# A change to a kernel

A Trainium2 kernel in raw Bass. Each change is traced through the code before it is run; then its result is given, and at the end why.

## The inputs

The reference program's inputs, by name, type and shape:

~~~text
x: float32 [16, 128, 256]
ctx_2048: float32 [16, 128, 256]
pos_BxS2: int32 [16, 128]
itok_BxS_4096_4607: int32 [16, 128]
L0_attn_wq: float32 [256, 256]
L0_attn_bq: float32 [256]
L0_attn_wk: float32 [256, 256]
L0_attn_bk: float32 [256]
L0_attn_wv: float32 [256, 256]
L0_attn_bv: float32 [256]
L0_attn_wo: float32 [256, 256]
L0_attn_bo: float32 [256]
L0_xattn_ssm_kernel: float32 [16, 256]
L0_xattn_D: float32 [16]
L0_ffn_gate_w: float32 [8, 256]
L0_ffn_w13: float32 [8, 512, 256]
L0_ffn_w2: float32 [8, 256, 256]
L0_ffn_sw1: float32 [256, 256]
L0_ffn_sw2: float32 [256, 256]
L0_ffn_sw3: float32 [256, 256]
L0_ffn_expert_bias: float32 [8]
L1_attn_Wq: float32 [256, 256]
L1_attn_Wk: float32 [256, 256]
L1_attn_Wv: float32 [256, 256]
L1_attn_Wo: float32 [256, 256]
L1_xattn_Wq: float32 [2048, 256]
L1_xattn_Wk: float32 [512, 256]
L1_xattn_Wv: float32 [512, 256]
L1_xattn_Wo: float32 [256, 2048]
L1_xattn_q_norm_w: float32 [128]
L1_xattn_k_norm_w: float32 [128]
L1_ffn_gate_w: float32 [16, 256]
L1_ffn_expert_gate_up: float32 [16, 352, 256]
L1_ffn_expert_down: float32 [16, 256, 176]
L1_ffn_shared_gate_up: float32 [1408, 256]
L1_ffn_shared_down: float32 [256, 704]
L1_ffn_shared_gate_vec: float32 [1, 256]
~~~

## The kernel

This version passes the check below. Parts that the changes do not touch are left out, as marked.

~~~python
from contextlib import ExitStack
import numpy as np
import concourse.bass as bass
from concourse import mybir
F32 = mybir.dt.float32
BF16 = mybir.dt.bfloat16
I32 = mybir.dt.int32
U32 = mybir.dt.uint32
ALU = mybir.AluOpType
ACT = mybir.ActivationFunctionType
AX = mybir.AxisListType
P = 128
NB = 16
D = 256
KC = D // P
NH = 16
LN_EPS = 1e-5
class Chain:
    def __init__(self, eng, sem, per, first=0):
        self.eng, self.sem, self.per, self.first = eng, sem, per, first
    def start(self, rnd):
        self.base, self.n = self.first + rnd * self.per, 0
    def link(self, ins):
        self.n += 1
        ins.then_inc(self.sem, 1)
        self.eng.wait_ge(self.sem, self.base + self.n)
    def end(self):
        assert self.n == self.per, (self.n, self.per)
class Loads:
    def __init__(self, nc, ctx, name, parts, room=None, behind=None):
        self.behind = behind
        self.sem = ctx.enter_context(nc.semaphore(name + "_loaded"))
# ... lines 33 to 69 left out
def periods(eng, period, first=1, last=2):
# ... lines 71 to 83 left out
def stage_semaphores(nc, ctx, prefix):
    made = []
    def sem(name):
        made.append(nc.alloc_semaphore(prefix + "_" + name))
        return made[-1]
# ... lines 89 to 95 left out
def bcast(ap, n):
    return ap.unsqueeze(2).to_broadcast([ap.shape[0], ap.shape[1], n])
# ... lines 98 to 102 left out
class ZeroRows:
    def __init__(self, nc, ctx, name, dram, rows, n):
        self.sem = ctx.enter_context(nc.semaphore(name + "_zeroed"))
        self.rows, self.n, self.total = rows, n, 16 * n
        self.dram = dram.rearrange("(n p r) d -> n p (r d)", p=P, n=n)
    def fetch(self, eng):
        for i in range(self.n):
            eng.dma_start(self.dram[i], self.rows).then_inc(self.sem, 16)
class Sorted:
    def __init__(self, sb, E, K, tiles):
        self.E, self.K, self.T = E, K, tiles
# ... lines 114 to 117 left out
        self.slot_u = sb("slot_u", [P, K, NB], U32)
# ... lines 119 to 125 left out
    def mark(self, nc, link, iota, idxf):
        E, K, four = self.E, self.K, [P, self.K, NB, self.E]
# ... lines 128 to 140 left out
    def place(self, nc, link, ps_rank, ps_count):
        E, K, cum = self.E, self.K, self.cum
# ... lines 143 to 154 left out
    def experts(self, nc, link, number):
        E, T = self.E, self.T
# ... lines 157 to 165 left out
    link(nc.vector.tensor_reduce(amax, v, AX.X, ALU.max, apply_absolute_value=True))
# ... lines 167 to 176 left out
def attention_stage(nc, g, name, w, biases, causal, to_conv, ahead, mxw=None):
    HD = D // NH
    X, ident = g["X"], g["ident"]
    with ExitStack() as ctx:
        sb = lambda n, s, dt=F32: ctx.enter_context(nc.sbuf_tensor(f"{name}_{n}", s, dt))
        sem = stage_semaphores(nc, ctx, name)
        ps = lambda n, s: ctx.enter_context(nc.psum_tensor(f"{name}_{n}", s, F32))
# ... lines 184 to 186 left out
        xs = sb("xs", [P, D])
# ... lines 188 to 195 left out
        sums = [sb(f"sums{u}", [P, NH]) for u in range(2)]
# ... lines 197 to 211 left out
        xs_in = sem("xs_in")
# ... lines 213 to 223 left out
        if mxw:
            mx_dram, mxq = mxw
# ... lines 226 to 232 left out
        with nc.Block() as block:
            @block.sync
            def _(sp):
                def row(b):
                    sp.wait_ge(xT_done, b)
                    sp.dma_start(xs[:], X[:, b, :]).then_inc(xs_in, 16)
                def weights(i, u):
                    if not isinstance(i, int):
                        sp.wait_ge(wq_ready, i - 1)
                    sp.dma_start(wv[u][:].rearrange("p n k -> p (n k)"),
                                 mx_dram[bass.ds(i, 1)].rearrange("a p k -> p (a k)")).then_inc(wv_in[u], 16)
# ... lines 244 to 260 left out
            def _(pe):
                pe.wait_ge(w.sem, w.total)
                pe.wait_ge(zeros_set, 1)
                def x_transposed(b):
                    pe.wait_ge(xs_in, 16 * b + 16)
# ... lines 266 to 285 left out
                def scores(b):
# ... lines 287 to 292 left out
                    for c in range(KC):
                        for r in range(4):
                            rows = slice(32 * r, 32 * r + 32)
# ... lines 296 to 305 left out
                def values(b, u, c):
                    if c == 0:
                        pe.wait_ge(v_in, b + 1)
                        if to_conv:
                            pe.wait_ge(nT_in, count(b - 1))
                        pe.wait_ge(y_read, b)
                    pe.wait_ge(pT_in, b * PG + 3 + c)
                    for e in range(2):
                        for t in range(4):
                            h = 8 * c + 2 * t + e
                            m = nc.tensor.matmul(ps_o[32 * t:32 * t + 32, 0, c, :], vz[u][:, h, :], probT[:, h, :],
                                                 start=e == 0, stop=e == 1)
                    if c == KC - 1:
                        m.then_inc(pv_done, 1)
# ... lines 320 to 332 left out
                def result_transposed(b, u):
                    pe.wait_ge(xn_ready, b + 1)
                    pe.wait_ge(nT_in, b)
                    pe.wait_ge(y_read, min(b + 2, NB) if isinstance(b, int) else b + 2)
# ... lines 337 to 339 left out
                def period(k, u, has):
                    if has(0):
                        scores(k)
                    if has(1):
                        x_transposed(k + 1)
                    if has(-1):
                        probs_transposed(k - 1, 0)
                        probs_transposed(k - 1, 1)
                    if has(-3) and to_conv:
                        result_transposed(k - 3, 1 - u)
                    if has(-1):
                        probs_transposed(k - 1, 2)
                        probs_transposed(k - 1, 3)
                        values(k - 1, 1 - u, 0)
                    if has(1):
                        project(k + 1)
                    if has(-1):
                        values(k - 1, 1 - u, 1)
                        sums_transposed(k - 1)
                    if has(1):
                        project_values(k + 1)
                    if has(-1):
                        output(k - 1)
# ... lines 363 to 367 left out
            def _(act):
# ... lines 369 to 407 left out
                def period(k, u, has):
                    if has(1):
                        x_in(k + 1)
                    if has(-1):
                        probs_in(k - 1, 0)
                        probs_in(k - 1, 1)
                    if has(-3) and to_conv:
                        result_in(k - 3)
                    if has(-1):
                        probs_in(k - 1, 2)
                        probs_in(k - 1, 3)
                    if has(0):
                        exps(k, u, 0)
                        exps(k, u, 1)
                    if has(1):
                        queries(k + 1)
                    if has(-1):
                        sums_in(k - 1)
                    if has(0):
                        exps(k, u, 2)
                        exps(k, u, 3)
# ... lines 429 to 432 left out
            def _(dve):
# ... lines 434 to 474 left out
                def reciprocals(b, u):
                    dve.wait_ge(p_ready, PG * b + PG)
                    dve.wait_ge(spread_ready, b)
                    nc.vector.reciprocal(rec[:], sums[u][:]).then_inc(rec_ready, 1)
# ... lines 479 to 509 left out
                def period(k, u, has):
                    quantise = mxw and (not isinstance(k, int) or 2 <= k < NB - 2)
                    if has(-1):
                        reciprocals(k - 1, 1 - u)
                    if has(0):
                        row_max(k)
                    if quantise:
                        weight_scales(k - 2, u)
                    if has(1):
                        keys(k + 1)
                    if has(-1):
                        divide(k - 1)
                    if has(1):
                        values_in(k + 1, 1 - u)
                    if quantise:
                        weights_rounded(k - 2, u)
                    if has(-1):
                        result(k - 1, 1 - u)
# ... lines 528 to 531 left out
            def _(pool):
# ... lines 533 to 537 left out
                def weights_scaled(i, u):
                    pool.wait_ge(winv_ready, i + 1)
                    nc.gpsimd.tensor_tensor(wv[u][:], wv[u][:], bcast(winv[u][:, :], BL), ALU.mult).then_inc(wscaled, 1)
                def weights_out(i, u):
                    pool.wait_ge(wrounded, i + 1)
                    nc.gpsimd.tensor_tensor(mxq[:, bass.ds(i, 1), :].rearrange("p a (n k) -> p (a n) k", k=BL), wv[u][:],
                                            bcast(wscale[u][:, :], BL), ALU.mult).then_inc(wq_ready, 1)
                def period(k, u, has):
                    quantise = mxw and (not isinstance(k, int) or 2 <= k < NB - 2)
                    if has(-1):
                        spread_reciprocals(k - 1)
                    if quantise:
                        weights_scaled(k - 2, u)
                        weights_out(k - 2, u)
                    if has(-1):
                        pool.wait_ge(ve_ready, k)
                        nc.gpsimd.tensor_tensor(rstd[:, 0:1], ve[:, 0:1], g["mhalf"][:, 0:1], ALU.pow).then_inc(rstd_ready, 1)
                periods(pool, period, *span)
def conv_stage(nc, g, w, th):
    H, I = 16, 8
    N = I * I * NB
    X, ident, QT, xT, gate = g["X"], g["ident"], g["QT"], g["xT"], w["gate"]
    with ExitStack() as ctx:
        sb = lambda n, s, dt=F32: ctx.enter_context(nc.sbuf_tensor(f"conv_{n}", s, dt))
        sem = stage_semaphores(nc, ctx, "conv")
# ... lines 563 to 582 left out
        with nc.Block() as block:
# ... lines 584 to 640 left out
            def _(act):
                act.wait_ge(w.sem, w.total)
                def head_pair(k):
                    for u in range(2):
                        h = 2 * k + u
                        act.wait_ge(y_done, count(h - 1))
                        nc.scalar.copy(toep[u][:], toeps[:, bass.ds(h, 1), :].rearrange("p a (c l) -> p (a c) l", c=2)).then_inc(toep_ready, 1)
# ... lines 648 to 687 left out
RHD = 128
MXE, MXK = 8, 2
MXTILES = 40
assert MXTILES * P >= NB * P * MXK + MXE * (P - 1) - P + 1
def mx_limits(nc, link, v, amax, least, most):
    link(nc.vector.tensor_reduce(amax, v, AX.X, ALU.max, apply_absolute_value=True))
    link(nc.vector.tensor_scalar(amax.bitcast(I32), amax.bitcast(I32), EXPONENT, None, ALU.bitwise_and))
    nc.vector.tensor_scalar(most, amax, 2.0 ** -118, 1.75, ALU.max, ALU.mult)
    return nc.vector.tensor_scalar(least, amax, 2.0 ** -118, ROUND * 2.0 ** -14, ALU.max, ALU.mult)
def mx_magic(nc, link, v, least, m):
    link(nc.vector.tensor_scalar(m.bitcast(I32), v.bitcast(I32), EXPONENT, None, ALU.bitwise_and))
    return nc.vector.scalar_tensor_tensor(m, m, ROUND, bcast(least, MXBL), ALU.mult, ALU.max)
def mx_clip(nc, link, out, v, most):
# ... lines 701 to 710 stand in the diff
    with ExitStack() as ctx:
        sb = lambda n, s, dt=F32: ctx.enter_context(nc.sbuf_tensor(f"mx_{n}", s, dt))
        bank = [ctx.enter_context(nc.psum_tensor(f"mx_bank{i}", [P, 512], F32)) for i in (0, 1, 4, 5, 6, 7)]
        bank16 = [ctx.enter_context(nc.psum_tensor(f"mx_half{i}", [P, 8, P], BF16)) for i in range(2)]
        sem = stage_semaphores(nc, ctx, "mx")
        sw13, sw2, ebias = w["sw13"], w["sw2"], w["ebias"]
        xT = g["xT"]
        acc = xT.rearrange("p b c s -> p b (c s)")
        sc, ch8 = sb("sc", [P, NB, E]), sb("ch8", [P, NB, E])
        m8, idx, idxf = sb("m8", [P, NB, 8]), sb("idx", [P, NB, 8], U32), sb("idxf", [P, NB, 8])
# ... lines 721 to 727 stand in the diff
        amax, xleast, xmost = sb("amax", [P, NX]), sb("xleast", [P, NX]), sb("xmost", [P, NX])
# ... lines 729 to 741 stand in the diff
        ps_t = bank[0][:, 0:F].rearrange("p (c s) -> p c s", c=F // P)
        ps_sy = bank[1][:, 0:D]
        ps_h = [bank[i] for i in (4, 5, 0, 1)]
# ... lines 745 to 747 left out
            sem("mask_ready"), sem("topn_ready"), sem("rank_done"), sem("slots_ready"), sem("map_ready"), sem("dve_route"))
        wt_done, wt_in, angles_in, angles_ready, trig_steps = (
            sem("wt_done"), sem("wt_in"), sem("angles_in"), sem("angles_ready"), sem("trig_steps"))
# ... lines 751 to 756 stand in the diff
            sem("hm_ready"), sem("hr_ready"), sem("hq_ready"), sem("dve_h"), sem("dve_clip"))
        qh_done, qh_in, y_done, y_in = sem("qh_done"), sem("qh_in"), sem("y_done"), sem("y_in")
        got_in = [sem(f"got_in{i}") for i in range(DEPTH)]
        sums, ve_ready, rstd_ready, x_out, dback, fence = (
            sem("sums"), sem("ve_ready"), sem("rstd_ready"), sem("x_out"), sem("dve_back"), sem("fence"))
        blocks = lambda a: a.rearrange("p t (n k) -> p (t n) k", k=MXBL)
        def groups(period, eng, lead, lag):
            def peeled(k):
                period(k // 2, k % 2, lambda i: 0 <= k + i < G)
            for k in range(-lead, 4):
                peeled(k)
            with eng.Fori(2, G // 2 - 1) as j:
                for u in range(2):
                    period(j, u, lambda i: True)
            for k in range(G - 2, G + lag):
                peeled(k)
        with nc.Block() as block:
# ... lines 774 to 779 stand in the diff
                    loads.fetch(sp)
# ... lines 781 to 795 stand in the diff
                    pe.wait_ge(wt_in, count(i - 1))
                    for t in range(WROWS):
                        for kc in range(KC):
# ... lines 799 to 827 left out
                def tokens_transposed(k):
                    u = k % 2
                    pe.wait_ge(xs_in[u], 16 * (k // 2) + 16)
# ... lines 831 to 834 left out
                    m.then_inc(xe_done, 1)
                def group_up(k, e):
                    pe.wait_ge(xe_in, k + 1)
                    for t in range(T):
                        pe.wait_ge(h_ready, count(T * (k - 1) + t + 1))
# ... lines 840 to 851 left out
                def group_down(k, e):
                    pe.wait_ge(qh_in, k + 1)
                    for t in range(T):
                        if t % 2 == 0:
                            pe.wait_ge(y_in, count(2 * (k - 1) + t // 2 + 1))
# ... lines 857 to 878 left out
                pe.wait_ge(sh_ready, FIRST)
                pe.wait_ge(acc_ready, FIRST)
                all_groups()
                pe.wait_ge(h_ready, MXTILES)
                shared_rows(FIRST, NB)
            @block.scalar
            def _(act):
# ... lines 886 to 893 left out
                def shared_silu(r):
                    act.wait_ge(up_done, r + 1)
                    act.wait_ge(sh_ready, count(r - 1))
                    nc.scalar.activation(sls[r % 2][:], ps_h[r % 2][:, 0:F], ACT.Silu).then_inc(ssilu, 1)
# ... lines 898 to 901 left out
                def weighted(i):
                    act.wait_ge(topn_ready, 1)
                    act.wait_ge(xq_ready, count(i - 1))
# ... lines 905 to 909 left out
                def period(j, u, has):
                    k = 2 * j + u
                    if has(1):
                        act.wait_ge(xe_done, k + 2)
                        if has(-1):
                            act.wait_ge(h_done, T * k)
                        nc.scalar.copy(xeT[1 - u].rearrange("p t c s -> p (t c) s"), ps_x[:]).then_inc(xe_in, 1)
                        for t in range(T):
                            act.wait_ge(h_done, T * (k + 1) + t + 1)
                            if has(0):
                                act.wait_ge(h_ready, T * k + t + 1)
                            nc.scalar.activation(sl[t][:], ps_h[t][:, 0:F], ACT.Silu).then_inc(silu_ready, 1)
                    if has(-1):
                        act.wait_ge(qh_done, k)
                        if has(-3):
                            act.wait_ge(y_done, 2 * (k - 2))
                        nc.scalar.copy(hqT[1 - u].rearrange("p t c s -> p (t c) s"), ps_q[:]).then_inc(qh_in, 1)
# ... lines 927 to 933 stand in the diff
                        weighted(i)
                    if i < FIRST:
                        shared_silu(i)
                    if i:
                        shared_in(i - 1)
                groups(period, act, 1, 1)
                for r in range(FIRST, NB + 1):
                    if r < NB:
                        shared_silu(r)
                    if r > FIRST:
# ... lines 944 to 946 left out
            def _(dve):
                ct = Chain(dve, trig_steps, 8)
                def angles(i):
                    if i == 0:
                        ct.start(0)
                        nc.vector.memset(quarter[:], float(np.pi / 2))
                        dve.wait_ge(angles_in, 32)
                        ct.link(nc.vector.tensor_copy(posf[:], pos[:]))
                        ct.link(nc.vector.tensor_tensor(sinv, bcast(posf[:, :], HF), freq[:, :].unsqueeze(1).to_broadcast([P, N, HF]), ALU.mult))
                    if i == 1:
                        ct.link(nc.vector.tensor_scalar(cosv, sinv, 1 / (2 * np.pi), None, ALU.mult))
                    if i == 2:
                        ct.link(nc.vector.tensor_scalar(cosv, cosv, NEAREST, NEAREST, ALU.add, ALU.subtract))
                    if i in (3, 4, 5):
                        ct.link(nc.vector.scalar_tensor_tensor(sinv, cosv, -TWO_PI[i - 3], sinv, ALU.mult, ALU.add))
                    if i == 6:
                        ct.link(nc.vector.tensor_scalar(sinv, sinv, 3.1415925, -3.1415925, ALU.min, ALU.max))
                    if i == 7:
                        nc.vector.scalar_tensor_tensor(cosv, sinv, -1.0, sinv, ALU.mult, ALU.max).then_inc(angles_ready, 1)
                        ct.end()
# ... lines 967 to 980 left out
                ch.link(nc.vector.tensor_tensor(order.slots.rearrange("p k b e -> p k (b e)"), order.oh.rearrange("p k b e -> p k (b e)"),
                                                sc.rearrange("p b e -> p (b e)").unsqueeze(1).to_broadcast([P, K, NB * E]), ALU.mult))
# ... lines 983 to 986 left out
                nc.vector.tensor_tensor(topn[:], top[:], den[:, :].unsqueeze(1).to_broadcast([P, K, NB]), ALU.mult).then_inc(topn_ready, 1)
                dve.wait_ge(rank_done, 1)
                order.place(nc, ch.link, ps_rank, ps_count).then_inc(slots_ready, 1)
                order.experts(nc, ch.link, g["number"]).then_inc(map_ready, 1)
                ch.end()
# ... lines 992 to 1005 stand in the diff
                    dve.wait_ge(ssilu, r + 1)
                    nc.vector.tensor_tensor(sh[r % 2][:], ps_h[r % 2][:, F:2 * F], sls[r % 2][:], ALU.mult).then_inc(sh_ready, 1)
                def accumulate(r):
                    dve.wait_ge(sy_done, r + 1)
                    nc.vector.tensor_tensor(acc[:, r, :], ps_sy, X[:, r, :], ALU.add).then_inc(acc_ready, 1)
                ch_ = Chain(dve, dh, 5)
                cc = Chain(dve, dc, 1)
# ... lines 1013 to 1018 stand in the diff
                            dve.wait_ge(silu_ready, T * k + t + 1)
                            nc.vector.tensor_tensor(hv[u][:, t, :], ps_h[t][:, F:2 * F], sl[t][:], ALU.mult).then_inc(h_ready, 1)
                        dve.wait_ge(h_ready, T * k + T)
                        ch_.start(k)
                        ch_.link(mx_limits(nc, ch_.link, blocks(hv[u]), amax[:], hleast[u][:], hmost[u][:]))
                    if has(-1):
                        cc.start(k - 1)
                        dve.wait_ge(hr_ready, k)
                        if has(-3):
                            dve.wait_ge(qh_done, k - 2)
                        mx_clip(nc, cc.link, blocks(hq[1 - u]), blocks(hv[1 - u]), hmost[1 - u][:, :]).then_inc(hq_ready, 1)
                        cc.end()
                    if has(0):
                        ch_.link(mx_magic(nc, ch_.link, blocks(hv[u]), hleast[u][:, :], blocks(hm[u])))
                        nc.vector.tensor_tensor(hv[u][:], hv[u][:], hm[u][:], ALU.add).then_inc(hm_ready, 1)
                        ch_.end()
                cb = Chain(dve, dback, 2 * NB)
                def combine(b):
                    dve.wait_ge(acc_ready, b + 1)
                    dve.wait_ge(got_in[b % DEPTH], 16 * K * (b // DEPTH + 1))
                    for k in range(K):
                        nc.vector.tensor_tensor(acc[:, b, :], acc[:, b, :], got[b % DEPTH][:, k, :], ALU.add).then_inc(sums, 1)
                        dve.wait_ge(sums, K * b + k + 1)
                    layer_norm_stats(nc, cb.link, acc[:, b, :], stats, mv[:, b, :], ve[:, b:b + 1], fence).then_inc(ve_ready, 1)
                def normalise(b):
                    dve.wait_ge(rstd_ready, b + 1)
                    nc.vector.tensor_scalar(X[:, b, :], acc[:, b, :], mv[:, b, 0:1], rstd[:, b:b + 1], ALU.subtract,
                                            ALU.mult).then_inc(x_out, 1)
                for i in range(NPAIR):
                    shared_hidden(i)
                    quantise(i)
                    if i:
# ... lines 1051 to 1062 stand in the diff
                            combine(b)
                            if b:
                                normalise(b - 1)
                        done += 2
# ... lines 1067 to 1071 left out
                cb.end()
                dve.wait_ge(x_out, NB)
            @block.gpsimd
# ... lines 1075 to 1107 stand in the diff
    with eng.Fori(0, NB // 2) as k:
        for u in range(2):
            body(2 * k + u, u)
# ... lines 1111 to 1129 left out
def cross_stage(nc, g, w, ctx_rows, cos_t, sin_t, ahead):
    H, KH, HD, HF = 16, 4, RHD, RHD // 2
    REP, NG, NT, NP_ = H // KH, KH, 2, H // 2
    EPS, SCALE = 1e-6, float(np.float32(1.0) / np.sqrt(np.float32(HD)))
    X, ident = g["X"], g["ident"]
    with ExitStack() as ctx:
        sb = lambda n, s, dt=F32: ctx.enter_context(nc.sbuf_tensor(f"x_{n}", s, dt))
        ps = lambda n, s, dt=F32: ctx.enter_context(nc.psum_tensor(f"x_{n}", s, dt))
# ... lines 1138 to 1140 left out
        xs, xT, cT = sb("xs", [P, D]), sb("xT", [P, KC, P]), sb("cT", [P, KC, P])
# ... lines 1142 to 1151 left out
        mx, nb, sums, rsum = sb("mx", [P, H]), sb("nb", [P, H]), sb("sums", [P, H]), sb("rsum", [P, H])
# ... lines 1153 to 1156 left out
        F = [ps(f"F{i}", [P, REP, P]) for i in range(4)]
# ... lines 1158 to 1162 left out
        sem = stage_semaphores(nc, ctx, "x")
# ... lines 1164 to 1168 left out
        with nc.Block() as block:
            @block.sync
            def _(sp):
                def row(b):
                    sp.wait_ge(S["xT_done"], b)
                    sp.dma_start(xs[:], X[:, b, :]).then_inc(S["xs_in"], 16)
                    sp.wait_ge(S["v_done"], 2 * b)
                    sp.dma_start(cT[:], ctx_rows[b] if isinstance(b, int) else
                                 ctx_rows[bass.ds(b, 1)].rearrange("a p c s -> p (a c) s")).then_inc(S["cT_in"], 16)
# ... lines 1178 to 1181 left out
            def _(pe):
# ... lines 1183 to 1200 left out
                def front(b, u, i):
                    if i == 0:
                        pe.wait_ge(S["xs_in"], 16 * b + 16)
# ... lines 1204 to 1243 left out
                def values(b, u, j):
                    pe.wait_ge(S["pT_in"], NP_ * b + 2 * j + 2)
                    pe.wait_ge(S["oT_in"], NG * b + j)
                    for kt in range(NT):
                        m = nc.tensor.matmul(ps_o.rearrange("p r d -> p (r d)"), v[u][:, kt, j * HD:(j + 1) * HD],
                                             pT[j % 2][:, kt].rearrange("p r s -> p (r s)"), start=kt == 0, stop=kt == NT - 1)
                    m.then_inc(S["pv_done"], 1)
# ... lines 1251 to 1276 left out
            def _(act):
                def square_queries(b, j):
                    act.wait_ge(S["q_done"], NG * b + j + 1)
                    act.wait_ge(S["q_parts"], count(NG * b + j - 1))
                    nc.scalar.activation(sqq[j % 2][:], F[QBANK[j]][:], ACT.Square).then_inc(S["qsq_ready"], 1)
                def take_queries(b, u, j):
                    act.wait_ge(S["qT_done"], NG * b + j + 1)
                    nc.scalar.copy(qT[u][:, j], F[QBANK[j]][:]).then_inc(S["qT_in"], 1)
                def front(b, u, i):
                    if i == 0:
                        act.wait_ge(S["xT_done"], b + 1)
                        act.wait_ge(S["q_done"], NG * b)
                        nc.scalar.copy(xT[:], F[0][:, 0:KC, :]).then_inc(S["xT_in"], 1)
                    if i == 1:
                        for t_ in range(NT):
                            act.wait_ge(S["k_done"], NT * b + t_ + 1)
                            act.wait_ge(S["k_parts"], count(NT * b + t_ - 1))
                            nc.scalar.activation(sqk[t_][:], F[t_][:], ACT.Square).then_inc(S["ksq_ready"], 1)
                    if i == 2:
                        act.wait_ge(S["pv_done"], count(NG * b - NG))
                        for t_ in range(NT):
                            act.wait_ge(S["v_done"], NT * b + t_ + 1)
                            nc.scalar.copy(v[u][:, t_, :], F[2 + t_].rearrange("p r d -> p (r d)")).then_inc(S["v_in"], 1)
                    if i in (3, 4, 5, 6):
                        square_queries(b, i - 3)
                    if i in (4, 5):
                        t_ = i - 4
                        act.wait_ge(S["kT_done"], NT * b + t_ + 1)
                        nc.scalar.copy(kT[u][:, :, t_, :], F[t_][:]).then_inc(S["kT_in"], 1)
# ... lines 1306 to 1345 left out
            def _(dve):
# ... lines 1347 to 1365 left out
                def keys_other(b, t_):
                    other_part(F[t_], 1 + t_, other[t_]).then_inc(S["k_parts"], 1)
# ... lines 1368 to 1378 left out
                def queries_other(b, j):
                    other_part(F[QBANK[j]], 0, other[j % 2]).then_inc(S["q_parts"], 1)
# ... lines 1381 to 1405 left out
                def normalise(b, i):
                    dve.wait_ge(S["exp_ready"], NP_ * b + i + 1)
                    nc.vector.reciprocal(rsum[:, 2 * i:2 * i + 2], sums[:, 2 * i:2 * i + 2]).then_inc(S["rsum_ready"], 1)
# ... lines 1409 to 1449 left out
            def _(pool):
# ... lines 1451 to 1455 left out
                def front(b, u, i):
# ... lines 1457 to 1465 left out
                    if i == 1:
                        cp.start(b)
                        for t_ in range(NT):
# ... lines 1469 to 1472 left out
                            nc.gpsimd.tensor_tensor(kr[t_][:], kr[t_][:], bcast(rk[t_][:, :], HD), ALU.mult).then_inc(S["k_ready"], 1)
# ... lines 1474 to 1476 left out
                    if i == 6:
                        pool.wait_ge(S["q_mean"], b + 1)
                        pool.wait_ge(S["rs_ready"], b)
                        nc.gpsimd.tensor_tensor(rq[:], ssq[:], g["mhalf"][:, 0:1].to_broadcast([P, H]), ALU.pow).then_inc(S["rq_ready"], 1)
# ... lines 1481 to 1492 left out
RE, RK = 16, 4
# ... lines 1494 to 1496 left out
TILES = (NB * P * RK + RE * (P - 1)) // P
def sparse_moe_stage(nc, g, w_sh, w_ex, zeroed, xbuf, ybuf, out):
    HID = SE * FI
    NCH, LASTK = -(-HID // P), HID % P
    FIRST = 8
    QROWS, NPAIR = 2, NB // 2
    DEPTH = 4
    X, ident = g["X"], g["ident"]
    with ExitStack() as ctx:
        sb = lambda n, s, dt=F32: ctx.enter_context(nc.sbuf_tensor(f"m_{n}", s, dt))
        bank = [ctx.enter_context(nc.psum_tensor(f"m_bank{i}", [P, 512], F32)) for i in range(8)]
        sem = stage_semaphores(nc, ctx, "m")
# ... lines 1509 to 1511 left out
        lg, mx, th, sig = sb("lg", [P, NB, RE]), sb("mx", [P, NB]), sb("th", [P, NB]), sb("sig", [P, NB])
# ... lines 1513 to 1515 left out
        expert, slot_u = order.expert, order.slot_u
        sls, hs, hTs = [sb(f"sls{u}", [P, FI]) for u in range(2)], [sb(f"hs{u}", [P, HID]) for u in range(2)], sb("hTs", [P, NCH, P])
        xs, xTt, sl, h, hT, ysb = ([sb(f"{n}{u}", shape) for u in range(2)] for n, shape in (
            ("xs", [P, D]), ("xTt", [P, KC, P]), ("sl", [P, FI]), ("h", [P, FI]), ("hT", [FH, 2, P]), ("ysb", [P, D])))
        got = [sb(f"got{i}", [P, RK, D]) for i in range(DEPTH)]
# ... lines 1521 to 1535 left out
        xs_in, y_stored = [sem(f"xs_in{u}") for u in range(2)], [sem(f"y_stored{u}") for u in range(2)]
        xT_done, xT_in, h_done, silu_ready, h_ready = sem("xT_done"), sem("xT_in"), sem("h_done"), sem("silu_ready"), sem("h_ready")
        hT_done, hT_in, y_done, y_read = sem("hT_done"), sem("hT_in"), sem("y_done"), sem("y_read")
        got_in = [sem(f"got_in{i}") for i in range(DEPTH)]
        sums = [sem(f"sums{u}") for u in range(2)]
# ... lines 1541 to 1553 left out
        with nc.Block() as block:
            @block.sync
            def _(sp):
                w_ex.fetch(sp)
                sp.wait_ge(scattered, 16 * RK * NB)
                def load(j, u, has):
                    k = 2 * j + u
                    if has(0):
                        if not isinstance(k, int) or k >= 2:
                            sp.wait_ge(xT_done, k - 1)
                        sp.dma_start(xs[u][:], xbuf[bass.ds(k * P, P), :]).then_inc(xs_in[u], 16)
                    if has(-4):
                        sp.wait_ge(y_read, k - 3)
                        sp.dma_start(ybuf[bass.ds((k - 4) * P, P), :], ysb[u][:]).then_inc(y_stored[u], 16)
# ... lines 1568 to 1573 left out
            def _(pe):
# ... lines 1575 to 1622 left out
                def tokens_transposed(k):
                    u = k % 2
                    pe.wait_ge(xs_in[u], 16 * (k // 2) + 16)
# ... lines 1626 to 1679 left out
                pe.wait_ge(acc_ready, FIRST)
                all_tiles()
                pe.wait_ge(y_read, TILES)
                shared_rows(FIRST, NB, lambda r, e: None)
            @block.scalar
            def _(act):
                for i in range(NPAIR):
                    act.wait_ge(qT_done, i + 1)
                    nc.scalar.copy(xT[:, QROWS * i:QROWS * i + QROWS], ps_q[i % 2][:]).then_inc(qT_in, 1)
                act.wait_ge(lg_ready, 1)
                nc.scalar.activation(pr[:], lg[:], ACT.Exp)
                nc.scalar.activation(th[:].unsqueeze(2), ps_l[:, :, RE:RE + 1], ACT.Tanh, scale=0.5).then_inc(exp_ready, 1)
# ... lines 1692 to 1733 left out
            def _(dve):
# ... lines 1735 to 1739 left out
                nc.vector.tensor_tensor(lg[:], ps_l[:, :, 0:RE], bcast(mx[:, :], RE), ALU.subtract).then_inc(lg_ready, 1)
# ... lines 1741 to 1757 left out
                order.place(nc, ch.link, ps_rank, ps_count).then_inc(slots_ready, 1)
                order.experts(nc, ch.link, g["number"]).then_inc(map_ready, 1)
# ... lines 1760 to 1771 left out
                def tile_period(j, u, has):
# ... lines 1773 to 1778 left out
                    if has(-1):
                        dve.wait_ge(y_done, k)
                        if has(-3):
                            dve.wait_ge(y_stored[1 - u], 16 * (j + (u - 1) // 2))
                        nc.vector.tensor_copy(ysb[1 - u][:], ps_y[1 - u]).then_inc(y_read, 1)
                cb = Chain(dve, dback, 2 * NB)
                cb.start(0)
                def combine(i):
                    dve.wait_ge(acc_ready, 2 * i + 2)
                    for u in range(2):
                        b = 2 * i + u
                        dve.wait_ge(got_in[b % DEPTH], 16 * RK * (b // DEPTH + 1))
                    for k in range(RK):
                        for u in range(2):
                            b = 2 * i + u
                            if k:
                                dve.wait_ge(sums[u], RK * i + k)
                            nc.vector.scalar_tensor_tensor(acc[:, b, :], got[b % DEPTH][:, k, :], wk[:, b, k:k + 1], acc[:, b, :],
                                                           ALU.mult, ALU.add).then_inc(sums[u], 1)
                    for u in range(2):
                        b = 2 * i + u
                        dve.wait_ge(sums[u], RK * (i + 1))
# ... lines 1801 to 1827 left out
            def _(pool):
                pool.wait_ge(slots_ready, 1)
                pool.wait_ge(zeroed.sem, zeroed.total)
# ... lines 1831 to 1834 left out
                def gather(b):
                    if b >= DEPTH:
                        pool.wait_ge(sums[b % 2], RK * ((b - DEPTH) // 2 + 1))
                    for k in range(RK):
                        nc.gpsimd.indirect_dma_start(got[b % DEPTH][:, k, :], None, ybuf,
                                                     bass.IndirectOffsetOnAxis(ap=slot_u[:, k, b:b + 1], axis=0)).then_inc(got_in[b % DEPTH], 16)
# ... lines 1841 to 1843 left out
                for u in range(2):
                    pool.wait_ge(y_stored[u], 16 * ((TILES + 1 - u) // 2))
                for b in range(DEPTH):
                    gather(b)
                for b in range(NB):
                    if b % 2 == 0 and b + DEPTH < NB:
                        gather(b + DEPTH)
                        gather(b + DEPTH + 1)
                    deviation(b)
def build(nc, t, out):
    with ExitStack() as ctx:
# ... lines 1855 to 1861 stand in the diff
        g["freq_dram"] = t["c_freq"]
# ... lines 1863 to 1872 stand in the diff
                "bqk": ([P, 2, KC], t["L0_attn_bqk"]), "bv": ([P, D], t["L0_attn_bv"].to_broadcast([P, D])),
                "bo": ([P, D], t["L0_attn_bo"].to_broadcast([P, D]))})
            taps, d_tap = (part.enter_context(nc.sbuf_tensor(n, [NH, width], F32)) for n, width in (("taps", 3 * P + 1), ("d_tap", 1)))
            taps_in, taps_ready, taps_out = (ctx.enter_context(nc.semaphore(n)) for n in ("taps_in", "taps_ready", "taps_out"))
            taps_d = nc.dram_tensor("taps_d", (NH, 3 * P + 1), F32, kind="Internal").ap()
            kern = taps_d[:, 1:2 * P + 1]
            toeplitz = bass.AP(tensor=kern.tensor, offset=kern.offset, ap=[[1, P], list(kern.ap[0]), [1, 2 * P]])
# ... lines 1880 to 1908 left out
            attention_stage(nc, g, "a0", w_a0, True, True, True, ahead=[w_conv, zero_mx, zero_moe], mxw=(t["L0_ffn_mxw"], mxq))
            conv_stage(nc, g, w_conv, th)
        tables = ctx.enter_context(ExitStack())
        cos_t = tables.enter_context(nc.sbuf_tensor("cos_t", [P, NB, 2, RHD // 2], F32))
        sin_t = tables.enter_context(nc.sbuf_tensor("sin_t", [P, NB, 2, RHD // 2], F32))
        w_a1 = Loads(nc, tables, "w_a1", {k: ([P, KC, D], t["L1_attn_" + k]) for k in ("wq", "wk", "wv", "wo")})
        first = ctx.enter_context(ExitStack())
        w_mx = Loads(nc, first, "w_mx", {
            "sw13": ([P, KC, 2 * D], t["L0_ffn_sw13"]),
# ... lines 1918 to 1924 stand in the diff
            w_sh = Loads(nc, outer, "w_sh", {
                "gate": ([P, KC, RE + 1], t["L1_ffn_gate"]),
                "gu": ([P, KC, SE, 2 * FI], t["L1_ffn_shared_gu"]), "down": ([P, -(-SE * FI // P), D], t["L1_ffn_shared_down"])},
                room)
            with ExitStack() as part:
                w_x = Loads(nc, part, "w_x", {
                    "wq": ([P, KC, 16 * RHD], t["L1_xattn_wq"]), "wk": ([P, KC, 4 * RHD], t["L1_xattn_wk"]),
                    "wv": ([P, KC, 4 * RHD], t["L1_xattn_wv"]), "wo": ([P, 16, D], t["L1_xattn_wo"]),
                    "nw": ([P, 2 * RHD], t["L1_xattn_nw"].to_broadcast([P, 2 * RHD]))})
# ... lines 1934 to 1942 left out
def kernel(**inputs):
# ... lines 1944 to 1971 left out
    h["L1_ffn_shared_gu"] = a["L1_ffn_shared_gate_up"].reshape(2, SE, FI, KC, P).transpose(4, 3, 1, 0, 2).reshape(P, KC, SE, 2 * FI)
    down = a["L1_ffn_shared_down"].T
    h["L1_ffn_shared_down"] = np.pad(down, ((0, -len(down) % P), (0, 0))).reshape(-1, P, D).transpose(1, 0, 2)
    p = np.arange(P)
    h["c_ident"] = np.eye(P, dtype=np.float32)
    h["c_half"] = np.stack([(p // 16) % 2 == 0, (p // 16) % 2 == 1], 1).astype(np.float32)
    h["c_causal"] = np.where(p[None, :] <= p[:, None], 0.0, -1e30).astype(np.float32)
    h["c_iota"] = np.broadcast_to(np.arange(NH, dtype=np.float32), (P, NH))
    freq = np.float32(1) / np.power(np.float32(10000.0), np.arange(0, RHD, 2, dtype=np.float32) / np.float32(RHD))
# ... lines 1981 to 1986 stand in the diff
    for n, v in h.items():
        v = np.ascontiguousarray(v)
        arrays["in_" + n] = v
        t[n] = nc.dram_tensor("in_" + n, v.shape, mybir.dt.from_np(v.dtype), kind="ExternalInput").ap()
    out = nc.dram_tensor("out", (NB, P, D), F32, kind="ExternalOutput").ap()
# ... lines 1992 to 1994 left out
~~~

## The check

Each version is built for the chip and then run in the instruction-level simulator with its race detector on. The run must end, and the outputs must be finite and agree with the reference within bounds. A version can fail by a data race, a semaphore race, a deadlock, NaN or inf, wrong values, a read of memory that it has not written, or a refusal by the build. The simulator fills memory that was never written with NaN and refuses most reads of bytes that still belong to an earlier tile. The race detector takes semaphore waits and drains, with what follows from them, as order. Queue order serves between TensorE's matmuls and transposes, except in the row-tile case below; on another engine it does not order a compute instruction's write after an earlier compute instruction's read, whatever the distance. It also counts as data races, when nothing orders them, two engines on one PSUM bank and 32-partition quadrant, reads included; two matmuls from different row tiles of one tiling mode into one bank and quadrant; and two Pool instructions in which different Q7 cores both read or both write the same 16 partitions, the cores being counted from each operand's start partition. A wait on an engine's compute instruction covers its earlier compute instructions. Most reads of SBUF or PSUM bytes last written under another tensor's name are refused, padding included.

## Change 1, to the kernel above

~~~diff
--- before.py
+++ after.py
@@ -701,10 +701,12 @@
     link(nc.vector.tensor_tensor(v, v, bcast(most, MXBL), ALU.min))
     return nc.vector.scalar_tensor_tensor(out, bcast(most, MXBL), -1.0, v, ALU.mult, ALU.max)
 MXBL = 32
-def sparse_mx_stage(nc, g, w, th, q, w13q, w2q, pos_dram, cos_t, sin_t, zeroed, xbuf, ybuf, ahead):
+MXW = D + 2
+MXSPARE = MXTILES * P
+def sparse_mx_stage(nc, g, w, th, q, w13q, w2q, pos_dram, cos_t, sin_t, marks_dram, zeroed, xbuf, ybuf, ahead):
     E, K, F = MXE, MXK, D
     QROWS, NPAIR = 2, NB // 2
-    FIRST, DEPTH = 8, 4
+    FIRST, DEPTH, GAP = 8, 8, 5
     T, G = 4, MXTILES // 4
     NX = QROWS * K * D // MXBL
     X, ident, ident_b = g["X"], g["ident"], g["ident_b"]
@@ -721,7 +723,9 @@
         top, den, topn = sb("top", [P, K, NB]), sb("den", [P, NB]), sb("topn", [P, K, NB])
         order = Sorted(sb, E, K, MXTILES)
         expert, slot_u = order.expert, order.slot_u
-        xq = sb("xq", [P, NB, K, D], BF16)
+        xq = sb("xq", [P, NB, K, MXW], BF16)
+        marks, place_u = sb("marks", [P, NB * K + MXTILES]), sb("place_u", [P, MXTILES], U32)
+        place, spare = marks[:, 0:NB * K].rearrange("p (b k) -> p b k", k=K), marks[:, NB * K:]
         HF, N = RHD // 2, NB * 2
         pos, posf, freq, quarter = sb("pos", [P, N], I32), sb("posf", [P, N]), sb("freq", [P, HF]), sb("quarter", [P, 1])
         cosv, sinv = (a.rearrange("p b t f -> p (b t) f") for a in (cos_t, sin_t))
@@ -729,13 +733,13 @@
         sls, sh = ([sb(f"{n}{u}", [P, F]) for u in range(2)] for n in ("sls", "sh"))
         shT = sb("shT", [P, F // P, P])
         xs, xeT, hq, hqT = ([sb(f"{n}{u}", shape, BF16) for u in range(2)] for n, shape in (
-            ("xs", [P, T, D]), ("xeT", [P, T, KC, P]), ("hq", [P, T, F]), ("hqT", [P, T, F // P, P])))
+            ("xs", [P, T, MXW]), ("xeT", [P, T, KC, P]), ("hq", [P, T, F]), ("hqT", [P, T, F // P, P])))
         sl = [sb(f"sl{u}", [P, F]) for u in range(T)]
         hv, hm, ysb = ([sb(f"{n}{u}", [P, T, D]) for u in range(2)] for n in ("hv", "hm", "ysb"))
         xv = [hv[u].rearrange("p (r k) d -> p r k d", r=QROWS) for u in range(2)]
         xm = hm[0].rearrange("p (r k) d -> p r k d", r=QROWS)
         hleast, hmost = ([sb(f"{n}{u}", [P, NX]) for u in range(2)] for n in ("hleast", "hmost"))
-        got = [sb(f"got{i}", [P, K, D]) for i in range(DEPTH)]
+        got = [a[:, K * i:K * (i + 1), :] for a in hv + hm for i in range(T // K)]
         stats, mv, ve, rstd = sb("stats", [P, 6]), sb("mv", [P, NB, 2]), sb("ve", [P, NB]), sb("rstd", [P, NB])
         ps_rank = bank[3][:, 0:NB * E].rearrange("p (b e) -> p b e", e=E)
         ps_count = bank[2][:, 0:E]
@@ -751,6 +755,7 @@
         xv_ready, xq_ready, dx, scattered = sem("xv_ready"), sem("xq_ready"), sem("dve_x"), sem("scattered")
         up_done, ssilu, sh_ready, sT_done, sT_in, sy_done, acc_ready = (
             sem("up_done"), sem("ssilu"), sem("sh_ready"), sem("sT_done"), sem("sT_in"), sem("sy_done"), sem("acc_ready"))
+        marks_in, marked, place_ready = sem("marks_in"), sem("marked"), sem("place_ready")
         xs_in, y_stored = [sem(f"xs_in{u}") for u in range(2)], [sem(f"y_stored{u}") for u in range(2)]
         xe_done, xe_in, h_done, silu_ready, h_ready = sem("xe_done"), sem("xe_in"), sem("h_done"), sem("silu_ready"), sem("h_ready")
         hm_ready, hr_ready, hq_ready, dh, dc = (
@@ -774,6 +779,7 @@
             @block.sync
             def _(sp):
                 w.fetch(sp)
+                sp.dma_start(marks[:], marks_dram).then_inc(marks_in, 16)
                 sp.dma_start(pos[:], pos_dram).then_inc(angles_in, 16)
                 sp.dma_start(freq[:], g["freq_dram"]).then_inc(angles_in, 16)
                 for loads in ahead:
@@ -781,15 +787,20 @@
                 sp.wait_ge(scattered, 16 * K * NB)
                 def period(j, u, has):
                     k = 2 * j + u
-                    if has(0):
-                        if not isinstance(k, int) or k >= 2:
-                            sp.wait_ge(xe_done, k - 1)
-                        sp.dma_start(xs[u][:], xbuf[bass.ds(k * T * P, T * P), :].rearrange("(t p) d -> p t d", p=P)).then_inc(xs_in[u], 16)
-                    if has(-3):
-                        sp.wait_ge(y_in, 2 * (k - 2))
-                        sp.dma_start(ybuf[bass.ds((k - 3) * T * P, T * P), :].rearrange("(t p) d -> p t d", p=P),
-                                     ysb[1 - u][:]).then_inc(y_stored[1 - u], 16)
-                groups(period, sp, 0, 3)
+                    if not isinstance(k, int) or k >= 2:
+                        sp.wait_ge(xe_done, k - 1)
+                        sp.wait_ge(place_ready, k - 1)
+                    sp.dma_start(xs[u][:], xbuf[bass.ds(k * T * P, T * P), :].rearrange("(t p) d -> p t d", p=P)).then_inc(xs_in[u], 16)
+                def values(b):
+                    sp.dma_start(got[b % DEPTH][:], ybuf[MXSPARE + b * P * K:MXSPARE + (b + 1) * P * K, :].rearrange(
+                        "(p k) d -> p k d", k=K)).then_inc(got_in[b % DEPTH], 16)
+                groups(period, sp, 0, 0)
+                for u in range(2):
+                    sp.wait_ge(y_stored[u], 16 * T * (G // 2))
+                for b in range(NB):
+                    if b >= DEPTH:
+                        sp.wait_ge(sums, K * (b - DEPTH + 1))
+                    values(b)
             @block.tensor
             def _(pe):
                 def weights_transposed(i):
@@ -927,7 +938,7 @@
                         for i in range(2):
                             act.wait_ge(y_done, 2 * (k - 1) + i + 1)
                             if i == 0 and has(-3):
-                                act.wait_ge(y_stored[1 - u], 16 * (j + (u - 1) // 2))
+                                act.wait_ge(y_stored[1 - u], 16 * T * (j + (u - 1) // 2))
                             nc.scalar.copy(ysb[1 - u][:, 2 * i:2 * i + 2, :], ps_y[i]).then_inc(y_in, 1)
                 for i in range(NPAIR + 1):
                     if i < NPAIR:
@@ -992,14 +1003,16 @@
                 cx = Chain(dve, dx, 8)
                 def quantise(i):
                     v, m = (a.rearrange("p r k (n j) -> p (r k n) j", j=MXBL) for a in (xv[i % 2], xm))
-                    q = xq[:, QROWS * i:QROWS * i + QROWS].rearrange("p r k (n j) -> p (r k n) j", j=MXBL)
+                    most = xmost.rearrange("p (a n) -> p a n", n=D // MXBL).unsqueeze(3).to_broadcast([P, QROWS * K, D // MXBL, MXBL])
                     cx.start(i)
                     dve.wait_ge(xv_ready, i + 1)
                     cx.link(mx_limits(nc, cx.link, v, amax[:], xleast[:], xmost[:]))
                     cx.link(mx_magic(nc, cx.link, v, xleast[:, :], m))
                     cx.link(nc.vector.tensor_tensor(v, v, m, ALU.add))
                     cx.link(nc.vector.tensor_tensor(v, v, m, ALU.subtract))
-                    mx_clip(nc, cx.link, q, v, xmost[:, :]).then_inc(xq_ready, 1)
+                    cx.link(nc.vector.tensor_tensor(v, v, bcast(xmost[:, :], MXBL), ALU.min))
+                    nc.vector.scalar_tensor_tensor(xq[:, QROWS * i:QROWS * i + QROWS, :, 0:D].rearrange("p r k (n j) -> p (r k) n j", j=MXBL), most, -1.0,
+                                                   xv[i % 2].rearrange("p r k (n j) -> p (r k) n j", j=MXBL), ALU.mult, ALU.max).then_inc(xq_ready, 1)
                     cx.end()
                 def shared_hidden(r):
                     dve.wait_ge(sT_done, count(r - 1))
@@ -1013,6 +1026,10 @@
                 def period(j, u, has):
                     k = 2 * j + u
                     if has(0):
+                        dve.wait_ge(marks_in, 16)
+                        dve.wait_ge(xs_in[u], 16 * j + 16)
+                        nc.vector.tensor_tensor(place_u[:, bass.ds(k * T, T)].unsqueeze(2), xs[u][:, :, D:MXW].bitcast(F32),
+                                                spare[:, bass.ds(k * T, T)].unsqueeze(2), ALU.max).then_inc(place_ready, 1)
                         if has(-2):
                             dve.wait_ge(hq_ready, k - 1)
                         for t in range(T):
@@ -1051,12 +1068,15 @@
                         accumulate(i - 1)
                 accumulate(FIRST - 1)
                 dve.wait_ge(xq_ready, NPAIR)
+                for i in range(GAP):
+                    angles(i)
                 groups(period, dve, 0, 1)
                 cb.start(0)
                 done = 0
                 for r in range(FIRST, NB):
                     shared_hidden(r)
-                    angles(r - FIRST)
+                    if r - FIRST + GAP < 8:
+                        angles(r - FIRST + GAP)
                     if r > FIRST:
                         accumulate(r - 1)
                         for b in range(done, done + 2):
@@ -1075,33 +1095,30 @@
             def _(pool):
                 pool.wait_ge(slots_ready, 1)
                 pool.wait_ge(zeroed.sem, zeroed.total)
+                pool.wait_ge(marks_in, 16)
+                nc.gpsimd.tensor_copy(xq[:, :, :, D:MXW].bitcast(F32), place.unsqueeze(3)).then_inc(marked, 1)
+                pool.wait_ge(marked, 1)
                 for b in range(NB):
                     if b % QROWS == 0:
                         pool.wait_ge(xq_ready, b // QROWS + 1)
                     for k in range(K):
                         nc.gpsimd.indirect_dma_start(xbuf, bass.IndirectOffsetOnAxis(ap=slot_u[:, k, b:b + 1], axis=0),
                                                      xq[:, b, k, :], None).then_inc(scattered, 16)
-                def period(j, u, has):
-                    k = 2 * j + u
-                    if has(0):
+                for k in range(G + 1):
+                    if k < G:
                         pool.wait_ge(hm_ready, k + 1)
-                        nc.gpsimd.tensor_tensor(hv[u][:], hv[u][:], hm[u][:], ALU.subtract).then_inc(hr_ready, 1)
-                groups(period, pool, 0, 0)
-                def gather(b):
-                    if b >= DEPTH:
-                        pool.wait_ge(sums, K * (b - DEPTH + 1))
-                    for k in range(K):
-                        nc.gpsimd.indirect_dma_start(got[b % DEPTH][:, k, :], None, ybuf,
-                                                     bass.IndirectOffsetOnAxis(ap=slot_u[:, k, b:b + 1], axis=0)).then_inc(got_in[b % DEPTH], 16)
-                for u in range(2):
-                    pool.wait_ge(y_stored[u], 16 * (G // 2))
-                for b in range(DEPTH):
-                    gather(b)
+                        nc.gpsimd.tensor_tensor(hv[k % 2][:], hv[k % 2][:], hm[k % 2][:], ALU.subtract).then_inc(hr_ready, 1)
+                    if k:
+                        pool.wait_ge(place_ready, k)
+                        for t in range(T):
+                            if t % 2 == 0:
+                                pool.wait_ge(y_in, 2 * (k - 1) + t // 2 + 1)
+                            n = T * (k - 1) + t
+                            nc.gpsimd.indirect_dma_start(ybuf, bass.IndirectOffsetOnAxis(ap=place_u[:, n:n + 1], axis=0),
+                                                         ysb[1 - k % 2][:, t, :], None).then_inc(y_stored[1 - k % 2], 16)
                 for b in range(NB):
                     pool.wait_ge(ve_ready, b + 1)
                     nc.gpsimd.tensor_tensor(rstd[:, b:b + 1], ve[:, b:b + 1], g["mhalf"][:, 0:1], ALU.pow).then_inc(rstd_ready, 1)
-                    if b + DEPTH < NB:
-                        gather(b + DEPTH)
 def nothing(b, u):
     pass
 def each_pair(eng, body):
@@ -1855,7 +1872,7 @@
         g = {}
         sb = lambda n, s, dt=F32: ctx.enter_context(nc.sbuf_tensor(n, s, dt))
         for n, s in (("X", [P, NB, D]), ("ident", [P, P]), ("half", [P, 2]), ("causal", [P, P]), ("mhalf", [P, 1]), ("iota", [P, NH]),
-                     ("tri", [P, P]), ("number", [P, TILES]), ("zero", [P, 4 * D])):
+                     ("tri", [P, P]), ("number", [P, TILES]), ("zero", [P, 4 * MXW])):
             g[n] = sb(n, s)
         for n in ("ident_b", "tri_b", "ones_b"):
             g[n] = sb(n, [P, P], BF16)
@@ -1863,10 +1880,10 @@
         started, stored = ctx.enter_context(nc.semaphore("started")), ctx.enter_context(nc.semaphore("stored"))
         mxq = sb("mxq", [P, WG, WROWS * D], BF16)
         g["xT"], th = sb("xT", [P, NB, KC, P]), sb("th", [P, NB, MXE])
-        scratch = {n: nc.dram_tensor(n, (rows * P, D), dt, kind="Internal").ap() for n, rows, dt in (
-            ("mx_in", MXTILES, BF16), ("mx_out", MXTILES, F32), ("moe_in", TILES + 1, F32), ("moe_out", TILES, F32))}
+        scratch = {n: nc.dram_tensor(n, (rows * P, width), dt, kind="Internal").ap() for n, rows, width, dt in (
+            ("mx_in", MXTILES, MXW, BF16), ("mx_out", MXTILES + MXK * NB, D, F32), ("moe_in", TILES + 1, D, F32), ("moe_out", TILES, D, F32))}
         zero_mx = ZeroRows(nc, ctx, "mx", scratch["mx_in"], g["zero"][:].bitcast(BF16), MXTILES // 8)
-        zero_moe = ZeroRows(nc, ctx, "moe", scratch["moe_in"], g["zero"][:], (TILES + 1) // 4)
+        zero_moe = ZeroRows(nc, ctx, "moe", scratch["moe_in"], g["zero"][:, 0:4 * D], (TILES + 1) // 4)
         with ExitStack() as part:
             w_a0 = Loads(nc, part, "w_a0", {
                 **{k: ([P, KC, D], t["L0_attn_" + k]) for k in ("wq", "wk", "wv", "wo")},
@@ -1918,7 +1935,7 @@
             "sw2": ([P, KC, D], t["L0_ffn_sw2"]), "ebias": ([P, 8], t["L0_ffn_ebias"].to_broadcast([P, 8]))})
         w13q = first.enter_context(nc.sbuf_tensor("w13q", [P, 8, KC, 2 * D], BF16))
         w2q = first.enter_context(nc.sbuf_tensor("w2q", [P, 8, KC, D], BF16))
-        sparse_mx_stage(nc, g, w_mx, th, mxq, w13q, w2q, t["pos"], cos_t, sin_t, zero_mx, scratch["mx_in"], scratch["mx_out"], ahead=[w_a1])
+        sparse_mx_stage(nc, g, w_mx, th, mxq, w13q, w2q, t["pos"], cos_t, sin_t, t["c_mxmarks"], zero_mx, scratch["mx_in"], scratch["mx_out"], ahead=[w_a1])
         first.close()
         with ExitStack() as outer:
             room = Room(mxq.rearrange("p g k -> p (g k)").bitcast(F32))
@@ -1981,6 +1998,8 @@
     h["c_freq"] = np.broadcast_to(freq.astype(np.float32), (P, RHD // 2))
     h["c_tri"] = np.triu(np.ones((P, P), np.float32), 1)
     h["c_number"] = np.broadcast_to(np.arange(TILES, dtype=np.float32), (P, TILES))
+    h["c_mxmarks"] = np.concatenate([(MXSPARE + MXK * (np.arange(NB)[None, :, None] * P + p[:, None, None]) + np.arange(MXK)).reshape(P, -1),
+                                     np.arange(MXTILES)[None, :] * P + p[:, None]], 1).astype(np.float32)
     h["c_mhalf"] = np.full((P, 1), -0.5, np.float32)
     nc = _bacc.Bacc("TRN2", target_bir_lowering=False, num_devices=1)
     arrays, t = {}, {}
~~~

### Trace

1. Hunks in order.
   - Stage header: `MXW = D + 2` = 258, `MXSPARE = MXTILES * P` = 5120, a new argument `marks_dram`, `DEPTH` 4 to 8, `GAP` = 5.
   - Buffers: `xq` and `xs` get rows of 258 bf16. New `marks` [P, 72] and `place_u` [P, 40] U32. `got` becomes eight views of `hv` and `hm`.
   - Semaphores `marks_in`, `marked`, `place_ready`.
   - SP: loads `marks`; the period now only loads `xs`; new `values(b)` with one DMA per b on `got_in`.
   - ACT: the `y_stored` wait is scaled by T.
   - DVE: `quantise` writes strided `xq`; the period writes `place_u`; `angles` calls are moved.
   - Pool: copies marks into `xq`, scatters `ysb` to `ybuf`; the gathers are removed.
   - build/host: `zero` is wider, `mx_in` width is 258, `mx_out` gains 32*P rows, `c_mxmarks` is added.

2. Zero rows. `mx_in` has 5120 rows and n = 5, so r = 8 and each partition takes 8*258 = 2064 bf16 = 4128 bytes. `zero` is 4*258 fp32 = 4128 bytes, so they match. For moe, TILES = 79, 80 row blocks over n = 20 give r = 4 and 1024 fp32, matching `zero[:, 0:4 * D]`. The set of `zero` itself is in lines left out.

3. Marks. Token marks run from 5120 to 5120 + 2*2047 + 1 = 9215; spare marks run from 0 to 5119. `ALU.max` of a zeroed slot gives its spare row, and of a filled slot its token row. All are exact in fp32. Does the low half of such an fp32, seen as bf16, form a NaN? At most 13 mantissa bits are used, bits 22 to 10, so the low half has exponent bits 14..10 at most and bits 9..7 zero; no exponent of 255 arises. The view `D:MXW` starts at byte 512 with rows of 516 bytes, a multiple of 4, which meets the alignment rule the Trainium skill states under "SBUF — State Buffer".

4. Marks ordering. The Pool copy waits `marks_in` 16, increments `marked`, and waits on it before the scatters. DVE writes only `0:D` of each row and Pool only `D:MXW`, so the bytes are disjoint. The scatter of b waits `xq_ready`. These accesses are ordered.

5. `quantise` chain. Links: `mx_limits` 2 inside and 1 outside, `mx_magic` 1 and 1, add and subtract 2, min 1, total 8. `Chain(dve, dx, 8)` agrees. The last instruction has three free dimensions, [4, 8, 32]. Is that too many for scalar_tensor_tensor? The output has steps 258, 32, 1, and its last two merge; `most` has steps 8, 1, 0, and its first two merge; the value operand is fully contiguous. Each pattern therefore reduces to at most two free dimensions. Whether the builder reduces them is not shown, and the Trainium skill does not give a limit for this instruction. The question stays a small build risk.

6. `xs` reuse. For k = 2, SP waits `xe_done` 1 and `place_ready` 1, so both readers of group 0 are done. For k = 4 inside `Fori(2, 4)` it waits 3 and 3. `groups(..., 0, 0)` runs k = 0..3, 4..7, 8..9. DVE group k waits `xs_in[u]` at 16*j + 16; for k = 9 that is 80, and five loads give 80. The load of k needs the place operation of k-2, earlier in DVE order, so no cycle arises.

7. Pool loop. At k it subtracts group k, then scatters group k-1 after `place_ready` k and `y_in` 2(k-1)+1, then +2. `y_in` for k-1 needs `hr_ready` k, already raised in the preceding trip. ACT rewrites `ysb` of parity 1-u after 64*(j + (u-1)//2). For k = 3 (j = 1, u = 1) it writes group 2 after 64, the four scatters of group 0. For k = 4 it writes group 3 after 64 on the other semaphore, group 1. Both counts are right.

8. `got` over `hv` and `hm`. SP waits `y_stored[u]` at 16*4*5 = 320 for each parity; 5 groups of 4 scatters give 320. Group 9's `ysb` follows from its clip, which read `hv[1]` last, and the clip follows Pool's subtraction, which read `hm[1]`. The aliased bytes are free when `values(0)` starts.

9. `angles`. Calls 0 to 4 come before the groups, then r = 8, 9, 10 give 5, 6, 7. `Chain(dve, trig_steps, 8)` still has its links in order.

10. `got_in`, supply against demand. The removed `gather(b)` issued K = 2 DMAs per b, each adding 16. The new line `sp.dma_start(got[b % DEPTH][:], ...).then_inc(got_in[b % DEPTH], 16)` issues one, adding 16. The consumer `combine` is in no hunk and still reads `dve.wait_ge(got_in[b % DEPTH], 16 * K * (b // DEPTH + 1))`. At b = 0 it waits for `got_in[0]` ≥ 16*2*1 = 32, while `values(0)` brings 16.

11. Can another increment fill the gap? The next DMA on `got_in[0]` is `values(8)`. Before it SP runs `sp.wait_ge(sums, K * (b - DEPTH + 1))`, which is `sums` ≥ 2. `sums` is raised only by the adds in `combine`, after its `got_in` wait, so it is 0. SP waits on DVE and DVE waits on SP. Even without that wait, b = 8 would want 64 with only 32 ever supplied. Pool no longer touches `got_in`, and the Trainium skill page "DMA: Bandwidth & Descriptors" has a DMA post no more than its stated 16.

12. Downstream, Pool waits `ve_ready` 1 and DVE never reaches the `layer_norm_stats` of b = 0. PE, with `shared_rows(FIRST, NB)`, cannot release DVE, since `sy_done` and `acc_ready` are unrelated to `got_in`.

13. Weighing. The new scatters, marks, aliasing and `xs` reuse are all ordered by waits. The builder's treatment of the three-dimensional operand is the only earlier possible failure. The wait for 32 against a supply of 16 is certain on every schedule. The forecast is a hang at the first `combine`, with SP stopped at `values(8)`.

Verdict before the run: it deadlocks (chance of passing: 2 in 100).

### Result

The version deadlocked.

~~~text
DeadlockException: Deadlock detected!
simulate(): machine quiescent with 24 timeline(s) still parked — deadlock:
  core 0 I-2593: parked on SemWait { wait: SyncWait { sync_type: semaphore, id: 162, ant_name: Some("mx_sums"), wait_mode: sem_ge_imm, wait_value: Some(2), wait_reg: None }, receive_overhead_ns: 0 }
  core 0 I-4251: parked on SemWait { wait: SyncWait { sync_type: semaphore, id: 128, ant_name: Some("mx_sh_ready"), wait_mode: sem_ge_imm, wait_value: Some(11), wait_reg: None }, receive_overhead_ns: 29 }
  core 0 I-4688: parked on SemWait { wait: SyncWait { sync_type: semaphore, id: 129, ant_name: Some("mx_sT_done"), wait_mode: sem_ge_imm, wait_value: Some(11), wait_reg: None }, receive_overhead_ns: 4 }
  core 0 I-5352: parked on SemWait { wait: SyncWait { sync_type: semaphore, id: 154, ant_name: Some("mx_got_in0"), wait_mode: sem_ge_imm, wait_value: Some(32), wait_reg: None }, receive_overhead_ns: 7 }
  core 0 I-5890: parked on SemWait { wait: SyncWait { sync_type: semaphore, id: 163, ant_name: Some("mx_ve_ready"), wait_mode: sem_ge_imm, wait_value: Some(1), wait_reg: None }, receive_overhead_ns: 35 }
[cut]
~~~

## Trying a fix

Steps 10 and 11 found it: I-5352 is `combine(0)` on `mx_got_in0` for 16 * 2 * 1 = 32 against one increment of 16 from `values(0)`; I-2593 is SP before `values(8)`, on `mx_sums` 2. The consumer's count must drop K, since one DMA now fills both k.

~~~diff
--- before.py
+++ after.py
@@ -1053,5 +1053,5 @@
                 def combine(b):
                     dve.wait_ge(acc_ready, b + 1)
-                    dve.wait_ge(got_in[b % DEPTH], 16 * K * (b // DEPTH + 1))
+                    dve.wait_ge(got_in[b % DEPTH], 16 * (b // DEPTH + 1))
                     for k in range(K):
                         nc.vector.tensor_tensor(acc[:, b, :], acc[:, b, :], got[b % DEPTH][:, k, :], ALU.add).then_inc(sums, 1)
~~~

The eight buffers now want 16 for b below 8 and 32 for b from 8 to 15, exactly what one DMA per b supplies. `values(8)` waits for `sums` 2, which `combine(0)` raises, so the cycle is gone. The full 16 still means that all data has landed. The tail behind the hang was never run: aliased `got` views, the row order of `ybuf` and left-out final lines could hide another fault, though the printed orders and counts agree. Chance of passing: 87 in 100.

The patched version passed the check.

The run confirms that a count of 16 per use of a slot frees `combine` and that the check finds no fault in the tail behind it; the patched version was not run on a chip. The patch cures the fault. The wait still covers both rows, which one DMA now brings, so no overlap and no part of the change is given up.

## Why change 1 failed

The deciding rule, supply against demand on a semaphore, comes from the code. The Trainium skill's "DMA: Bandwidth & Descriptors" adds that the full 16 means the data has landed. Before the change, `gather(b)` issued K DMAs into the slot's semaphore, so the factor K in the wait of `combine` was right. A chip would hang likewise (not run).

The trace in hindsight. The forecast was right, and by the real cause. Steps 10 and 11 decided it, and they hold. Step 12's account of Pool at `ve_ready` 1 matches the message. The doubt in step 5 about the three-dimensional operand is settled for build and simulator: the build did not refuse it, and the patched version keeps it. Step 2 left the set of `zero` to unprinted lines. The orderings claimed in steps 4 and 6 to 8 agree with the pass of the patched version, which keeps those lines.

To carry over. When several DMAs per slot are merged into one, or moved to another queue, recount what each slot's semaphore receives and compare it with every wait on it, including waits in functions the diff does not touch.
